# A change to a kernel

A Trainium2 kernel in raw Bass. Each change is traced through the code before it is run; then its result is given, and at the end why.

## The inputs

From the reference program:

~~~python
kernel_name = 'mk_seq_preln_d1_jaxref_r8_6383b8'
~~~

The reference program's inputs, by name, type and shape:

~~~text
L0_attn_x: float32 [8, 512, 128]
L0_attn_Wq: float32 [128, 128]
L0_attn_bq: float32 [128]
L0_attn_Wk: float32 [128, 128]
L0_attn_bk: float32 [128]
L0_attn_Wv: float32 [128, 128]
L0_attn_bv: float32 [128]
L0_attn_q_scale: float32 [8]
L0_attn_q_bias: float32 [8]
L0_attn_k_scale: float32 [8]
L0_attn_k_bias: float32 [8]
L0_attn_v_scale: float32 [8]
L0_attn_v_bias: float32 [8]
L0_attn_Wo: float32 [128, 128]
L0_attn_bo: float32 [128]
L0_ffn_w_gate: int32 [384, 128]
L0_ffn_w_up: int32 [384, 128]
L0_ffn_w_down: int32 [128, 384]
~~~

## The kernel

This version passes the check below. Parts that the changes do not touch are left out, as marked.

~~~python
import numpy as np
import concourse.bass as bass
from concourse import mybir
from contextlib import ExitStack
F32 = mybir.dt.float32
F16 = mybir.dt.float16
I32 = mybir.dt.int32
ALU = mybir.AluOpType
ACT = mybir.ActivationFunctionType
AX = mybir.AxisListType
B, S, D = 8, 512, 128
NH, HD = 16, 8
HID = 384
P = 128
NT = S // P
NF = HID // P
NG = 4
NU = NG * NT
STRIP = 32
HC = HD + 1
NO = 2
SLOTS = 4
SHIFT_SLOT = SLOTS - 1
SHIFT_UNITS = (2.0 ** 15, 2.0 ** 5, 1.0)
SHIFTS = len(SHIFT_UNITS)
LN_EPS, HEAD_EPS = 1e-5, 1e-6
# ... lines 27 to 38 stand in the diff
        7: ["b_x2T"], 8: ["b_g0"], 9: ["b_u0"], 10: ["c_OT0", "b_g1"], 11: ["b_u1"],
# ... lines 40 to 53 stand in the diff
    def same_bank(p):
        return BANK[p] == BANK[piece]
# ... lines 56 to 72 left out
def wait_apart(eng, sem, value, passed):
    at_least(eng, sem, value)
    eng.sem_inc(passed, 1)
def build(nc, x_d, Wq_d, bq_d, Wk_d, bk_d, Wv_d, bv_d, qs_d, qb_d, ks_d, kb_d, vs_d, vb_d, Wo_d, bo_d,
          wg_d, wu_d, wd_d, parts_d, out_d):
    ctx = ExitStack()
    with ctx:
        def sb(name, shape, dt=F32):
            return ctx.enter_context(nc.sbuf_tensor(name, shape, dt))
        def ps(name, shape, dt=F32):
            return ctx.enter_context(nc.psum_tensor(name, shape, dt))
        def sem(name):
            return ctx.enter_context(nc.semaphore(name))
        ident = sb("ident", [P, P])
        wraw = sb("wraw", [P, 6, D])
        head_sum = sb("head_sum", [P, 6 * NH])
        wqkv = sb("wqkv", [P, 6, D])
        affine = sb("affine", [P, 6])
        q_aff = sb("q_aff", [P, 2])
# ... lines 92 to 96 left out
        wg_i = sb("wg_i", [P, NF, D], I32)
        wu_i = sb("wu_i", [P, NF, D], I32)
        wd_i = sb("wd_i", [P, NF, D], I32)
        wg_f = sb("wg_f", [P, NF, D])
        wu_f = sb("wu_f", [P, NF, D])
        wd_f = sb("wd_f", [P, NF, D])
# ... lines 103 to 105 left out
        neg_half = sb("neg_half", [P, NT])
        prm = sb("prm", [P, 4, HD])
# ... lines 108 to 127 stand in the diff
        shift_pick = sb("shift_pick", [P, HD])
# ... lines 129 to 134 stand in the diff
        rs1 = sb("rs1", [P, NT])
        xn = sb("xn", [P, NT, D])
        xnT = sb("xnT", [P, S])
# ... lines 138 to 143 left out
        hv = sb("hv", [P, 3, NT, NH])
        hy = sb("hy", [P, 3, NT, NH])
# ... lines 146 to 148 left out
        parts = sb("parts", [P, 2, 2, S], F16)
        qst = sb("qst", [P, NG, S], F16)
        kst = sb("kst", [P, NG, S], F16)
        vaug = sb("vaug", [P, NT, NH, STRIP])
# ... lines 153 to 155 left out
        on = sb("on", [P, NT, D])
# ... lines 157 to 172 left out
        y = sb("y", [P, NT, D])
        scores = ps("scores", [P, 4, S])
# ... lines 175 to 182 stand in the diff
        parts_stored = sem("parts_stored")
        stackA_loaded = sem("stackA_loaded")
# ... lines 185 to 188 left out
        passed = sem("passed")
        filled = sem("filled")
# ... lines 191 to 196 stand in the diff
        bo2_done = sem("bo2_done")
        wT_filled = sem("wT_filled")
        wT_copied = sem("wT_copied")
        bound_step = sem("bound_step")
        flag_ready = sem("flag_ready")
        shift_step = sem("shift_step")
        shift_filled = sem("shift_filled")
        shift_stored = sem("shift_stored")
# ... lines 205 to 210 stand in the diff
        rs1_done = sem("rs1_done")
        xn_done = sem("xn_done")
        xT_filled = sem("xT_filled")
        xnT_done = sem("xnT_done")
# ... lines 215 to 223 left out
        hv_done = sem("hv_done")
        hv_v_done = sem("hv_v_done")
        seed_done = sem("seed_done")
        newton = sem("newton")
        rsqrt_done = sem("rsqrt_done")
# ... lines 229 to 231 left out
        part_done = sem("part_done")
# ... lines 233 to 269 left out
        read_out.update({f"g{j}": (ga_done, NF, j) for j in range(NF)})
        read_out.update({f"u{j}": (h_done, NF, j) for j in range(NF)})
# ... lines 272 to 278 stand in the diff
        x2Ts = [side[:, 2, :], oacc[:, :]]
        last_gates = [scores[:, j, :] for j in range(NF)]
        last_ups = [scores[:, 3, :], side[:, 0, :], side[:, 1, :]]
        last_downs = [oacc[:, 0:D], side[:, 2, 0:D], scores[:, 0, 0:D], scores[:, 1, 0:D]]
# ... lines 283 to 294 stand in the diff
                    wait_apart(sp, stackB_loaded, 16 * STACK_DMAS * b, passed)
                for part, places in enumerate(PLACES):
                    wait_apart(sp, part_done, 2 * b + part + 1, passed)
                    for which, slot, step, n in places:
                        src = parts[:, part:part + 1, which, :]
# ... lines 300 to 305 stand in the diff
                for which, stack in ((0, qst), (1, kst)):
                    src = parts_d[which].rearrange("(c q) r s -> (q r) c s", c=NG)
                    sp.dma_start(stack[:, 2 * half:2 * half + 2, :], src[:, 2 * half:2 * half + 2, :])\
                      .then_inc(loaded, 16)
            def load_res(b):
                wait_apart(sp, xbo_done, b, passed)
                sp.dma_start(x_res[:, :, :], x_t[b, :, :, :]).then_inc(xres_loaded, 16)
            def store_out(b):
                wait_apart(sp, y_done, b + 1, passed)
                sp.dma_start(out_t[b, :, :, :], y[:, :, :]).then_inc(out_stored, 16)
            def shift_rows(i):
                sp.wait_ge(mx_part_done, SHIFTS * (i + 1))
# ... lines 318 to 321 left out
                sp.wait_ge(maxes_stored, 16 * NH * (i + 1))
                sp.dma_start(qst[:, :, :], parts_d[0].rearrange("(c q) r s -> (q r) c s", c=NG)).then_inc(shift_loaded, 16)
                sp.wait_ge(shift_loaded, 16 * (i + 1))
# ... lines 325 to 343 stand in the diff
            load_res(0)
# ... lines 345 to 353 stand in the diff
            def turn(i, phase):
                load_stack(i, 1, stackB_loaded)
# ... lines 356 to 378 left out
        def _(pool):
# ... lines 380 to 395 left out
            def residual(b):
                pool.wait_ge(xres_loaded, 16 * (b + 1))
                at_least(pool, x2_done, b)
                pool.tensor_tensor(out=x_bo[:, :, :], in0=x_res[:, :, :],
# ... lines 400 to 411 stand in the diff
                    .then_inc(shift_step, 1)
                pool.wait_ge(shift_step, 1)
# ... lines 414 to 426 left out
                pool.wait_ge(shift_step, 8)
                pool.tensor_tensor(out=shift_col[:, 0:1], in0=shift_col[:, 0:1], in1=shift_col[:, 2:3], op=ALU.add)\
# ... lines 429 to 437 stand in the diff
                if "a" in PHASES[phase]:
                    v_squares(i + 1)
                if "b" in PHASES[phase]:
# ... lines 441 to 446 stand in the diff
            turn(B - 2, "near")
            turn(B - 1, "last")
# ... lines 449 to 452 left out
        def _(act):
            for k, src in enumerate((Wq_d, Wk_d, Wv_d)):
# ... lines 455 to 464 stand in the diff
            def copy_o(b, o):
                act.wait_ge(pv_done, NU * b + NU // NO * (o + 1))
                at_least(act, OT_filled, NO * b + o)
                act.activation(osb[:, :], oacc[:, :], ACT.Copy).then_inc(osb_done, 1)
# ... lines 469 to 488 stand in the diff
                    kt = u % NT
                    at_least(act, pv_done, NU * i + u - NT + 1)
                    for c in range(2):
                        act.wait_ge(qk_done, 2 * NU * i + 2 * u + c + 1)
                        act.activation(probs[:, kt, 2 * c:2 * c + 2, :], scores[:, 2 * c:2 * c + 2, :], ACT.Exp,
                                       scale=unscale[:, 0:1].bitcast(F32)).then_inc(exp_done, 1)
                        if c == 0 and u == NU // NO + 1:
# ... lines 496 to 502 stand in the diff
                        tanh(i - 1, j, side[:, BANK[f"b_g{j}"], :])
            turn(0, "first")
# ... lines 505 to 509 left out
            act.wait_ge(pv_done, NU * B)
# ... lines 511 to 516 left out
        def _(pe):
            pe.wait_ge(filled, 3)
            for _ in range(WARM_UP):
                pe.matmul(scores[:, 3, 0:P], ident[:, :], ident[:, :], start=True, stop=True)
            def prepare_later_weights():
                for m, w in enumerate((wg_f, wu_f, wd_f)):
                    pe.wait_ge(ints_floated, m + 1)
# ... lines 524 to 530 stand in the diff
                    done, per_sequence, place = read_out[p[2:]]
                    at_least(pe, done, per_sequence * b + place + 1)
                return side[:, BANK[piece], :]
            def transposes(dst, src, tiles=range(NT)):
                for k, t in enumerate(tiles):
                    last = pe.transpose(dst[:, k * P:(k + 1) * P], src(t), ident[:, :])
                return last
            def strips(out, weights, moving, start=True, stop=True):
                for c in range(NG):
                    cols = slice(STRIP * c, STRIP * (c + 1))
                    last = pe.matmul(out[cols, :], weights[:, cols], moving, start=start, stop=stop)
# ... lines 542 to 607 left out
            def row_max_scores(i):
# ... lines 609 to 616 left out
                wait_apart(pe, mx_taken, NH * NT * (i + 1), passed)
                pe.transpose(scores[0:NH * NT, 0, 0:P], mx[:, :, :], ident[:, :]).then_inc(mxT_filled, 1)
                pe.wait_ge(shift_loaded, 16 * (i + 1))
# ... lines 620 to 642 stand in the diff
                        piece(name, i, [] if name in SECOND_HALVES else occupants_before(phase, i, name))
                    if u >= 1 or phase != "first":
# ... lines 645 to 683 left out
            for j in range(NF):
                pe.wait_ge(h_done, NF * (B - 1) + j + 1)
                for t in range(NT):
                    down = pe.matmul(last_downs[t], hT[:, j, t * P:(t + 1) * P], wdT[:, j, :],
                                     start=(j == 0), stop=(j == NF - 1))
                    if j == NF - 1:
# ... lines 690 to 709 stand in the diff
                dve.wait_ge(bo2_filled, 1)
                dve.tensor_tensor(out=bo2_row[:, :], in0=scores[:, 3, 0:D], in1=bo_row[:, :], op=ALU.add)\
                   .then_inc(bo2_done, 1)
            def score_bound():
                steps = [0]
                def link(ins):
                    steps[0] += 1
                    ins.then_inc(bound_step, 1)
                    dve.wait_ge(bound_step, steps[0])
                dve.wait_ge(prm_loaded, 64)
# ... lines 720 to 722 left out
                link(dve.scalar_tensor_tensor(out=bnd[:, 4:6], in0=bnd[:, 0:2], scalar=float(HD), in1=bnd[:, 2:4],
                                              op0=ALU.mult, op1=ALU.add))
# ... lines 725 to 757 stand in the diff
                    dve.bn_stats(stats[:, t, :], src[:, t, :]).then_inc(stats_done, 1)
                for t in tiles:
                    wait_apart(dve, stats_done, NT * b + t + 1, passed)
                    dve.bn_aggr(mv[:, t, :], stats[:, t, :]).then_inc(mv_done, 1)
            def norm_apply(b, src, dst, mv, rs, rs_done, done, half=None):
                tiles, n = (range(NT), 0) if half is None else (half_tiles[half], half)
                dve.wait_ge(rs_done, b + 1 + n)
# ... lines 765 to 774 stand in the diff
                   .then_inc(xnT_done, 1)
            def centred(b, w):
                name, sem_f = (("e_q", q_filled), ("e_k", k_filled))[w]
                dve.wait_ge(sem_f, b + 1)
                dve.tensor_tensor(out=qk_c[:, w, :, :],
                                  in0=side[:, BANK[name], :].rearrange("p (t d) -> p t d", t=NT),
                                  in1=wqkv[:, 3 + w, :].unsqueeze(1).broadcast_to((P, NT, D)), op=ALU.add)\
                   .then_inc(qkc_done, 1)
            def centred_v(b):
                dve.wait_ge(v_filled, b + 1)
                at_least(dve, vaugB_done, b)
                dve.tensor_tensor(out=v_c[:, :, :],
                                  in0=side[:, BANK["a_v"], :].rearrange("p (t d) -> p t d", t=NT),
                                  in1=wqkv[:, 5, :].unsqueeze(1).broadcast_to((P, NT, D)), op=ALU.add)\
                   .then_inc(vc_done, 1)
            def sums_v(b):
                dve.wait_ge(vsq_done, b + 1)
                dve.reduce_sum(v_sum[:, :], v_sq[:, :, :].rearrange("p t (h d) -> p (t h) d", d=HD), AX.X)\
                   .then_inc(vsum_done, 1)
                dve.wait_ge(vsum_done, b + 1)
                dve.tensor_scalar(hv[:, 2, :, :].rearrange("p t h -> p (t h)"), v_sum[:, :], 1.0 / HD, HEAD_EPS,
                                  ALU.mult, ALU.add).then_inc(hv_v_done, 1)
            def sums_qk(b):
                dve.wait_ge(qksq_done, 2 * (b + 1))
                dve.reduce_sum(qk_sum[:, :], qk_sq[:, :, :, :].rearrange("p w t (h d) -> p (w t h) d", d=HD), AX.X)\
                   .then_inc(qksum_done, 1)
# ... lines 801 to 832 stand in the diff
                                      in1=hy[:, w, :, :].rearrange("p t h -> p (t h)").unsqueeze(2)
                                      .broadcast_to((P, NT * NH, HD)), op=ALU.mult).then_inc(qkn_done, 1)
            def affined(b, w):
                name = ("a_rq", "a_rk")[w]
                dve.wait_ge(r_filled, 2 * b + w + 1)
                sc, bi = ((q_aff[:, 0:1], q_aff[:, 1:2]), (k_aff[:, 0:1], k_aff[:, 1:2]))[w]
                dve.tensor_scalar(qk_f[:, w, :], side[:, BANK[name], :], sc, bi, ALU.mult, ALU.add).then_inc(qkf_done, 1)
            def first_part(b):
                at_least(dve, parts_stored, 16 * PART_DMAS * b)
                dve.wait_ge(qkf_done, 2 * (b + 1))
                dve.tensor_copy(parts[:, 0, :, :], qk_f[:, :, :]).then_inc(part_done, 1)
            def second_part(b):
                dve.wait_ge(part_done, 2 * b + 1)
                dve.tensor_tensor(out=parts[:, 1, :, :], in0=qk_f[:, :, :], in1=parts[:, 0, :, :], op=ALU.subtract)\
                   .then_inc(part_done, 1)
# ... lines 848 to 854 stand in the diff
                    last = dve.tensor_tensor(out=vaug[:, :, hs, HC * k:HC * k + HD], in0=v,
                                             in1=hy[:, 2, :, hs].unsqueeze(3).broadcast_to((P, NT, NG, HD)),
                                             op=ALU.mult)
                last.then_inc(vaugA_done if half == 0 else vaugB_done, 1)
            def divide(b, half):
# ... lines 860 to 864 left out
                for k in range(2):
                    last = dve.reciprocal(rinv[:, k, :, :], o[:, :, :, HC * k + HD])
# ... lines 867 to 909 left out
            def row_maxima(i):
# ... lines 911 to 918 left out
                dve.tensor_scalar(mx_parts[:, 0, :], top, 1.0 / SHIFT_UNITS[0], None, ALU.mult).then_inc(mx_part_done, 1)
                dve.wait_ge(mx_part_done, n + 1)
                dve.scalar_tensor_tensor(out=mx_rest[:, :], in0=mx_parts[:, 0, :], scalar=-SHIFT_UNITS[0], in1=top,
                                         op0=ALU.mult, op1=ALU.add).then_inc(mx_rest_done, 1)
# ... lines 923 to 925 left out
                dve.wait_ge(mx_part_done, n + 2)
# ... lines 927 to 969 stand in the diff
                    fill_v(i, 1)
# ... lines 971 to 997 left out
                if behind:
# ... lines 999 to 1013 stand in the diff
                    silu_up(i - 1, 2)
# ... lines 1015 to 1080 left out
    parts = nc.dram_tensor("parts_dram", (2, P, SLOTS, S), F16, kind="Internal").ap()
# ... lines 1082 to 1085 left out
~~~

## The check

Each version is built for the chip and then run in the instruction-level simulator with its race detector on. The run must end, and the outputs must be finite and agree with the reference within bounds. A version can fail by a data race, a semaphore race, a deadlock, NaN or inf, wrong values, a read of memory that it has not written, or a refusal by the build. The simulator fills memory that was never written with NaN and refuses most reads of bytes that still belong to an earlier tile. The race detector takes semaphore waits and drains, with what follows from them, as order. Queue order serves between TensorE's matmuls and transposes, except in the row-tile case below; on another engine it does not order a compute instruction's write after an earlier compute instruction's read, whatever the distance. It also counts as data races, when nothing orders them, two engines on one PSUM bank and 32-partition quadrant, reads included; two matmuls from different row tiles of one tiling mode into one bank and quadrant; and two Pool instructions in which different Q7 cores both read or both write the same 16 partitions, the cores being counted from each operand's start partition. A wait on an engine's compute instruction covers its earlier compute instructions. Most reads of SBUF or PSUM bytes last written under another tensor's name are refused, padding included.

## Change 1, to the kernel above

~~~diff
--- before.py
+++ after.py
@@ -27,12 +27,11 @@
 W_SCALE = float(np.float32(1.0 / 127.0))
 SCORE_BOUND = 60.0
 RSQRT_SEED = float(0x5F3759DF)
-EXPONENT = 0x7F800000
 UNIT = float(1 << 23)
 BIAS = 127
 TOP = 12
 PLACES = [[(0, 0, 1, 2), (1, 0, 2, 2)], [(0, 2, 1, 1), (1, 1, 1, 1)]]
-WARM_UP = 10
+WARM_UP = 18
 STACK_DMAS = 2
 PART_DMAS = sum(len(p) for p in PLACES)
 SIDE = {0: ["a_v"], 1: ["a_rq"], 2: ["b_OT1", "a_rk"], 3: ["b_onT", "e_xT"], 4: ["b_Wo"], 5: ["e_q"], 6: ["e_k"],
@@ -40,14 +39,18 @@
         12: ["b_g2"], 13: ["b_u2"], 14: ["b_d0"], 15: ["b_d1"]}
 BANK = {"a_v": 1, "a_rq": 2, "b_OT1": 0, "a_rk": 1, "b_onT": 2, "e_xT": 0, "b_Wo": 1, "e_q": 2, "e_k": 0, "b_x2T": 1,
         "b_g0": 2, "b_u0": 0, "c_OT0": 2, "b_g1": 1, "b_u1": 0, "b_g2": 1, "b_u2": 2, "b_d0": 0}
+FIRST_SIDE = {1: ["f_xT"], 2: ["f_q"], 3: ["f_k"], 4: ["a_v"], 6: ["e_xT"], 8: ["a_rq"], 9: ["a_rk", "e_q"], 10: ["e_k"],
+              11: ["c_OT0"]}
+BANK.update({"f_xT": 0, "f_q": 2, "f_k": 0})
 SECOND_HALVES = {"b_d1": "b_d0"}
-SIDE_ORDER = [p for u in range(NU) for p in SIDE.get(u, []) if p not in SECOND_HALVES]
-PHASES = {"first": "ace", "loop": "abce", "near": "abc", "last": "bc"}
-TURNS_AHEAD = {"e": 2, "a": 1, "c": 0, "b": -1}
-PROLOGUE = [("e_xT", -2), ("a_v", -1), ("e_q", -2), ("e_k", -2), ("a_rq", -1), ("a_rk", -1),
-            ("e_xT", -1), ("e_q", -1), ("e_k", -1)]
+PHASES = {"first": "face", "loop": "abce", "near": "abc", "last": "bc"}
+TURNS_AHEAD = {"e": 2, "f": 1, "a": 1, "c": 0, "b": -1}
+PROLOGUE = [("e_xT", -2), ("e_q", -2), ("e_k", -2), ("a_v", -1), ("a_rq", -1), ("a_rk", -1)]
+def slots_of(phase):
+    return FIRST_SIDE if phase == "first" else SIDE
 def pieces_of(phase):
-    return [p for p in SIDE_ORDER if p[0] in PHASES[phase]]
+    return [p for u in range(NU) for p in slots_of(phase).get(u, [])
+            if p[0] in PHASES[phase] and p not in SECOND_HALVES]
 def sequence_of(piece, i):
     return i + TURNS_AHEAD[piece[0]]
 def occupants_before(phase, i, piece):
@@ -108,20 +111,21 @@
         prm2 = sb("prm2", [P, 4, HD])
         bnd = sb("bnd", [P, 8])
         flag = sb("flag", [P, 1], I32)
+        prm_sq = sb("prm_sq", [P, 4, HD])
         size = sb("size", [P, 2, HD])
-        expo = sb("expo", [P, 2, HD], I32)
+        expo = sb("expo", [P, 2, HD])
         expo_sum = sb("expo_sum", [P, HD])
-        expo_top = sb("expo_top", [P, 1])
-        top_half = sb("top_half", [P, 1])
-        joint_raw = sb("joint_raw", [P, 1], I32)
+        expo_top = sb("expo_top", [P, 4])
         joint = sb("joint", [P, 1], I32)
         unscale = sb("unscale", [P, 1], I32)
         aff2 = sb("aff2", [P, 4])
         aff_size = sb("aff_size", [P, 2])
-        aff_expo = sb("aff_expo", [P, 2], I32)
+        aff_expo = sb("aff_expo", [P, 2])
         expo_gap = sb("expo_gap", [P, 1])
         joint_half = sb("joint_half", [P, 1])
-        factor_raw = sb("factor_raw", [P, 1], I32)
+        expo_fit = sb("expo_fit", [P, 1])
+        q_expo = sb("q_expo", [P, 1], I32)
+        k_expo = sb("k_expo", [P, 3])
         factors = sb("factors", [P, 2], I32)
         k_aff = sb("k_aff", [P, 2])
         shift_four = sb("shift_four", [P, NH // 2, HD])
@@ -129,6 +133,7 @@
         shift_col = sb("shift_col", [P, 3])
         shift_fill = sb("shift_fill", [P, 2, S], F16)
         x_in = sb("x_in", [P, NT, D])
+        x_in1 = sb("x_in1", [P, NT, D])
         stats1 = sb("stats1", [P, NT, 6])
         mv1 = sb("mv1", [P, NT, 2])
         ve1 = sb("ve1", [P, NT])
@@ -175,8 +180,11 @@
         oacc = ps("oacc", [P, S])
         side = ps("side", [P, 3, S])
         w_loaded = sem("w_loaded")
+        b_loaded = sem("b_loaded")
+        group_loaded = sem("group_loaded")
         prm_loaded = sem("prm_loaded")
         wi_loaded = sem("wi_loaded")
+        qk_aff_loaded = sem("qk_aff_loaded")
         aux_loaded = sem("aux_loaded")
         x_loaded = sem("x_loaded")
         xres_loaded = sem("xres_loaded")
@@ -191,6 +199,7 @@
         consts = sem("consts")
         head_sums_done = sem("head_sums_done")
         w_centred = sem("w_centred")
+        squares_own = sem("squares_own")
         small_done = sem("small_done")
         ints_floated = sem("ints_floated")
         bo2_filled = sem("bo2_filled")
@@ -205,6 +214,7 @@
         shift_cleared = sem("shift_cleared")
         size_step = sem("size_step")
         unscale_done = sem("unscale_done")
+        qk_aff_done = sem("qk_aff_done")
         stats1_done = sem("stats1_done")
         mv1_done = sem("mv1_done")
         ve1_done = sem("ve1_done")
@@ -272,7 +282,7 @@
         x_t = x_d.rearrange("b (p t) d -> b p t d", t=NT)
         out_t = out_d.rearrange("b (p t) d -> b p t d", t=NT)
         head_vec = [qs_d, qb_d, ks_d, kb_d, vs_d, vb_d]
-        N_W, N_AUX = 3 + 3, 6 + 2
+        N_W, N_QK_AFF, N_AUX = 3, 4, 2 + 2
         OTs = [side[:, 1, :], side[:, 0, :]]
         onTs = [scores[:, 1, :], scores[:, 2, :]]
         Wos = [scores[:, 0, :], scores[:, 3, :]]
@@ -283,12 +293,25 @@
         HALF_TILES = NT // 2
         half_cols = [slice(0, S // 2), slice(S // 2, S)]
         half_tiles = [range(0, HALF_TILES), range(HALF_TILES, NT)]
+        def store_own_parts(eng, which):
+            for part, places in enumerate(PLACES):
+                eng.wait_ge(part_done, part + 1)
+                for w, slot, step, n in places:
+                    if w == which:
+                        src = parts[:, part:part + 1, which, :]
+                        eng.dma_start(parts_d[which, :, slot:slot + step * (n - 1) + 1:step, :],
+                                      src if n == 1 else src.broadcast_to((P, n, S))).then_inc(parts_stored, 16)
+        def load_first_groups(eng, which, stack):
+            eng.wait_ge(parts_stored, 16 * PART_DMAS)
+            src = parts_d[which].rearrange("(c q) r s -> (q r) c s", c=NG)
+            for g, loaded in ((0, group_loaded), (1, stackA_loaded)):
+                eng.dma_start(stack[:, g, :], src[:, g, :]).then_inc(loaded, 16)
         block = ctx.enter_context(nc.Block())
         @block.sync
         def _(sp):
             def load_x(b):
                 if not (isinstance(b, int) and b == 0):
-                    wait_apart(sp, xn_done, NT * b, passed)
+                    wait_apart(sp, xn_done, NT * (1 if isinstance(b, int) and b == 2 else b), passed)
                 sp.dma_start(x_in[:, :, :], x_t[b, :, :, :]).then_inc(x_loaded, 16)
             def store_parts(b):
                 if not (isinstance(b, int) and b == 0):
@@ -300,6 +323,8 @@
                         sp.dma_start(parts_d[which, :, slot:slot + step * (n - 1) + 1:step, :],
                                      src if n == 1 else src.broadcast_to((P, n, S))).then_inc(parts_stored, 16)
             def load_stack(b, half, loaded):
+                if isinstance(b, int) and b == 0:
+                    assert half == 1
                 wait_apart(sp, parts_stored, 16 * PART_DMAS * (b + 1), passed)
                 if not (isinstance(b, int) and b == 0):
                     wait_apart(sp, qk_done, 2 * NU * b - (NU if half == 0 else 0), passed)
@@ -325,19 +350,22 @@
                 sp.dma_start(parts_d[0, :, SHIFT_SLOT, :], shift_fill[:, 0, :]).then_inc(shift_cleared, 16)
                 wait_apart(sp, shift_cleared, 16 * (i + 1), passed)
             load_x(0)
-            sp.wait_ge(w_loaded, 16 * N_W)
+            for k, src in enumerate(head_vec[:4]):
+                sp.dma_start(prm[:, k, :], src.rearrange("(a n) -> a n", a=1).broadcast_to((P, HD)))\
+                  .then_inc(prm_loaded, 16)
+            def load_affine(k, loaded):
+                sp.dma_start(affine[:, k:k + 1],
+                             head_vec[k].rearrange("(a d b) -> a d b", a=1, b=1).broadcast_to((NH, HD, 1)))\
+                  .then_inc(loaded, 16)
+            for k in range(4):
+                load_affine(k, qk_aff_loaded)
+            sp.dma_start(x_in1[:, :, :], x_t[1, :, :, :]).then_inc(x_loaded, 16)
             for dst, src in ((wg_i, wg_d.rearrange("(j p) d -> p j d", p=P)),
                              (wu_i, wu_d.rearrange("(j p) d -> p j d", p=P)),
                              (wd_i, wd_d.rearrange("p (j h) -> p j h", j=NF))):
                 sp.dma_start(dst[:, :, :], src).then_inc(wi_loaded, 16)
-            load_x(1)
-            for k, src in enumerate(head_vec[:4]):
-                sp.dma_start(prm[:, k, :], src.rearrange("(a n) -> a n", a=1).broadcast_to((P, HD)))\
-                  .then_inc(prm_loaded, 16)
-            for k, src in enumerate(head_vec):
-                sp.dma_start(affine[:, k:k + 1],
-                             src.rearrange("(a d b) -> a d b", a=1, b=1).broadcast_to((NH, HD, 1)))\
-                  .then_inc(aux_loaded, 16)
+            for k in range(4, 6):
+                load_affine(k, aux_loaded)
             sp.dma_start(wo_raw[:, :], Wo_d).then_inc(aux_loaded, 16)
             sp.dma_start(bo_row[:, :], bo_d.rearrange("(a n) -> a n", a=1).broadcast_to((P, D)))\
               .then_inc(aux_loaded, 16)
@@ -345,9 +373,9 @@
             sp.wait_ge(shift_filled, 2)
             for which in range(2):
                 sp.dma_start(parts_d[which, :, SHIFT_SLOT, :], shift_fill[:, which, :]).then_inc(shift_stored, 16)
-            store_parts(0)
+            store_own_parts(sp, 0)
             sp.wait_ge(shift_stored, 32)
-            load_stack(0, 0, stackA_loaded)
+            load_first_groups(sp, 0, qst)
             load_x(2)
             sp.wait_ge(flag_ready, 1)
             needs_max = sp.value_load(flag[0:1, 0:1], min_val=0, max_val=1)
@@ -400,12 +428,44 @@
                                    in1=bo2_row[:, :].unsqueeze(1).broadcast_to((P, NT, D)), op=ALU.add)\
                     .then_inc(xbo_done, 1)
             norm_power(0, mv1, ve1, rs1, mv1_done, ve1_done, rs1_done)
-            pool.memset(vaug[:, :, :, :], 0.0).then_inc(filled, 1)
-            pool.wait_ge(filled, 4)
-            for k in range(2):
-                ones = vaug[:, :, :, HC * k + HD].rearrange("p t (o k j) -> p k (t o) j", k=2, j=NG)[:, k, :, :]
-                pool.memset(ones, 1.0).then_inc(consts, 1)
             pool.memset(shift_fill[:, 0, :], 0.0).then_inc(shift_filled, 1)
+            def factors_of_scores():
+                steps = [0]
+                def link(ins):
+                    steps[0] += 1
+                    ins.then_inc(size_step, 1)
+                    pool.wait_ge(size_step, steps[0])
+                pool.wait_ge(prm_loaded, 64)
+                link(pool.tensor_tensor(out=prm_sq[:, :, :], in0=prm[:, :, :], in1=prm[:, :, :], op=ALU.mult))
+                link(pool.tensor_tensor(out=size[:, :, :], in0=prm_sq[:, 0:4:2, :], in1=prm_sq[:, 1:4:2, :], op=ALU.add))
+                link(pool.tensor_scalar(expo[:, :, :], size[:, :, :].bitcast(I32), 1.0 / UNIT, None, ALU.mult))
+                link(pool.tensor_tensor(out=expo_sum[:, :], in0=expo[:, 0, :], in1=expo[:, 1, :], op=ALU.add))
+                one = [expo_sum[:, d:d + 1] for d in range(HD)]
+                link(pool.tensor_scalar(expo_top[:, 0:1], one[0], one[1], one[2], ALU.max, ALU.max))
+                link(pool.tensor_scalar(expo_top[:, 1:2], expo_top[:, 0:1], one[3], one[4], ALU.max, ALU.max))
+                link(pool.tensor_scalar(expo_top[:, 2:3], expo_top[:, 1:2], one[5], one[6], ALU.max, ALU.max))
+                link(pool.tensor_scalar(expo_top[:, 3:4], expo_top[:, 2:3], one[7], 102.0, ALU.max, ALU.max))
+                link(pool.tensor_scalar(joint[:, :], expo_top[:, 3:4], -0.5, float(2 * TOP + 2 * BIAS),
+                                        ALU.mult, ALU.add))
+                pool.tensor_scalar(unscale[:, :], joint[:, :], -UNIT, 2 * BIAS * UNIT, ALU.mult, ALU.add)\
+                    .then_inc(unscale_done, 1)
+                pool.wait_ge(qk_aff_loaded, 16 * N_QK_AFF)
+                link(pool.tensor_tensor(out=aff2[:, :], in0=affine[:, 0:4], in1=affine[:, 0:4], op=ALU.mult))
+                link(pool.tensor_tensor(out=aff_size[:, :], in0=aff2[:, 0:4:2], in1=aff2[:, 1:4:2], op=ALU.add))
+                link(pool.tensor_scalar(aff_expo[:, :], aff_size[:, :].bitcast(I32), 0.25 / UNIT, None, ALU.mult))
+                link(pool.tensor_tensor(out=expo_gap[:, :], in0=aff_expo[:, 1:2], in1=aff_expo[:, 0:1], op=ALU.subtract))
+                link(pool.tensor_scalar(joint_half[:, :], joint[:, :], 0.5, 0.5 * BIAS, ALU.mult, ALU.add))
+                link(pool.tensor_tensor(out=expo_fit[:, :], in0=expo_gap[:, :], in1=joint_half[:, :], op=ALU.add))
+                link(pool.tensor_scalar(q_expo[:, :], expo_fit[:, :], 1.0, None, ALU.mult))
+                link(pool.tensor_scalar(factors[:, 0:1], q_expo[:, :], UNIT, None, ALU.mult))
+                link(pool.tensor_scalar(k_expo[:, 0:1], q_expo[:, :], -1.0, float(BIAS), ALU.mult, ALU.add))
+                link(pool.tensor_scalar(k_expo[:, 1:2], joint[:, :], 1.0, None, ALU.mult))
+                link(pool.tensor_tensor(out=k_expo[:, 2:3], in0=k_expo[:, 0:1], in1=k_expo[:, 1:2], op=ALU.add))
+                link(pool.tensor_scalar(factors[:, 1:2], k_expo[:, 2:3], UNIT, None, ALU.mult))
+                pool.tensor_scalar(q_aff[:, :], affine[:, 0:2], factors[:, 0:1].bitcast(F32), HD ** -0.5,
+                                   ALU.mult, ALU.mult).then_inc(qk_aff_done, 1)
+                pool.tensor_scalar(k_aff[:, :], affine[:, 2:4], factors[:, 1:2].bitcast(F32), None, ALU.mult)\
+                    .then_inc(qk_aff_done, 1)
             def shift_units():
                 rows = ident[:, :].rearrange("p (h d) -> p h d", d=HD)
                 pool.tensor_tensor(out=shift_four[:, :, :], in0=rows[:, 0:8, :], in1=rows[:, 8:16, :], op=ALU.add)\
@@ -429,9 +489,15 @@
                     .then_inc(shift_step, 1)
                 pool.wait_ge(shift_step, 9)
                 pool.tensor_copy(shift_fill[:, 1, :], shift_col[:, 0:1].broadcast_to((P, S))).then_inc(shift_filled, 1)
+            factors_of_scores()
             shift_units()
+            pool.wait_ge(xn_done, NT)
+            pool.memset(vaug[:, :, :, :], 0.0).then_inc(filled, 1)
+            pool.wait_ge(filled, 4)
+            for k in range(2):
+                ones = vaug[:, :, :, HC * k + HD].rearrange("p t (o k j) -> p k (t o) j", k=2, j=NG)[:, k, :, :]
+                pool.memset(ones, 1.0).then_inc(consts, 1)
             norm_power(1, mv1, ve1, rs1, mv1_done, ve1_done, rs1_done)
-            pool.wait_ge(bo2_done, 1)
             def turn(i, phase):
                 if "e" in PHASES[phase]:
                     norm_power(i + 2, mv1, ve1, rs1, mv1_done, ve1_done, rs1_done)
@@ -441,6 +507,7 @@
                     residual(i - 1)
                     norm_power(i - 1, mv2, ve2, rs2, mv2_done, ve2_done, rs2_done)
             turn(0, "first")
+            pool.wait_ge(bo2_done, 1)
             turn(1, "loop")
             with pool.Fori(2, B - 2) as i:
                 turn(i, "loop")
@@ -455,10 +522,11 @@
                 act.dma_start(wraw[:, k, :], src).then_inc(w_loaded, 16)
             for k, src in enumerate((bq_d, bk_d, bv_d)):
                 act.dma_start(wraw[:, 3 + k, :], src.rearrange("(a n) -> a n", a=1).broadcast_to((P, D)))\
-                   .then_inc(w_loaded, 16)
-            act.wait_ge(wi_loaded, 48)
-            for dst, src, factor in ((wg_f, wg_i, W_SCALE), (wu_f, wu_i, W_SCALE), (wd_f, wd_i, W_SCALE / 2)):
-                act.activation(dst[:, :, :], src[:, :, :], ACT.Copy, scale=factor).then_inc(ints_floated, 1)
+                   .then_inc(b_loaded, 16)
+            def floats():
+                act.wait_ge(wi_loaded, 48)
+                for dst, src, factor in ((wg_f, wg_i, W_SCALE), (wu_f, wu_i, W_SCALE), (wd_f, wd_i, W_SCALE / 2)):
+                    act.activation(dst[:, :, :], src[:, :, :], ACT.Copy, scale=factor).then_inc(ints_floated, 1)
             def tanh(b, j, gate):
                 act.wait_ge(g_filled, NF * b + j + 1)
                 act.activation(th[:, j, :], gate, ACT.Tanh, scale=0.5).then_inc(tanh_done, 1)
@@ -469,20 +537,21 @@
             def square(b, w):
                 act.wait_ge(qkc_done, 2 * b + w + 1)
                 act.activation(qk_sq[:, w, :, :], qk_c[:, w, :, :], ACT.Square).then_inc(qksq_done, 1)
+            square(0, 0)
+            square(0, 1)
             act.wait_ge(vc_done, 1)
             act.activation(v_sq[:, :, :], v_c[:, :, :], ACT.Square).then_inc(vsq_done, 1)
-            square(0, 0)
-            square(0, 1)
+            floats()
             for m, wT in enumerate((wgT, wuT, wdT)):
                 act.wait_ge(wT_filled, m + 1)
                 act.activation(wT[:, :, :], scores[:, m, 0:NF * P].rearrange("p (j d) -> p j d", j=NF), ACT.Copy)\
                    .then_inc(wT_copied, 1)
-            act.wait_ge(xT_filled, 2)
-            act.activation(xnT[:, :], side[:, BANK["e_xT"], :], ACT.Copy).then_inc(xnT_done, 1)
-            square(1, 0)
-            square(1, 1)
+            store_own_parts(act, 1)
+            act.wait_ge(shift_stored, 32)
+            load_first_groups(act, 1, kst)
             act.wait_ge(unscale_done, 1)
             SQUARES_AT = {6: 0, 7: 1}
+            FIRST_SQUARES_AT = {3: (1, 0), 4: (1, 1), 10: (2, 0), 11: (2, 1)}
             TANH_AT = {8: 0, 10: 1, 12: 2}
             def turn(i, phase):
                 for u in range(NU):
@@ -496,7 +565,9 @@
                             copy_o(i, 0)
                     if u == 0 and "b" in PHASES[phase]:
                         copy_o(i - 1, 1)
-                    if "e" in PHASES[phase] and u in SQUARES_AT:
+                    if phase == "first" and u in FIRST_SQUARES_AT:
+                        square(*FIRST_SQUARES_AT[u])
+                    if phase == "loop" and u in SQUARES_AT:
                         square(i + 2, SQUARES_AT[u])
                     if "b" in PHASES[phase] and u in TANH_AT:
                         j = TANH_AT[u]
@@ -524,7 +595,7 @@
                     for j in range(NF):
                         last = pe.transpose(scores[:, m, j * P:(j + 1) * P], w[:, j, :], ident[:, :])
                     last.then_inc(wT_filled, 1)
-                pe.wait_ge(small_done, 4)
+                pe.wait_ge(small_done, 2)
                 pe.matmul(scores[:, 3, 0:D], vb_rep[:, :], wo_raw[:, :], start=True, stop=True).then_inc(bo2_filled, 1)
             def bank_free(occupants, piece):
                 for p, b in occupants:
@@ -620,23 +691,29 @@
             for k, (name, turn_before) in enumerate(PROLOGUE):
                 if k == 1:
                     pe.wait_ge(w_centred, 1)
-                if name == "a_rq":
-                    prepare_later_weights()
                 piece(name, turn_before, occupant_in_prologue(k))
+            prepare_later_weights()
             pe.wait_ge(wT_copied, 3)
             pe.wait_ge(bo2_done, 1)
             pe.wait_ge(flag_ready, 1)
             needs_max = pe.value_load(flag[0:1, 0:1], min_val=0, max_val=1)
             def turn(i, phase):
-                pe.wait_ge(stackA_loaded, 16 * STACK_DMAS * (i + 1))
+                if phase == "first":
+                    pe.wait_ge(group_loaded, 32)
+                else:
+                    pe.wait_ge(stackA_loaded, 16 * STACK_DMAS * (i + 1))
                 with pe.If(needs_max > 0):
+                    if phase == "first":
+                        pe.wait_ge(stackA_loaded, 16 * STACK_DMAS)
                     pe.wait_ge(stackB_loaded, 16 * STACK_DMAS * (i + 1))
                     at_least(pe, exp_done, 2 * NU * i)
                     row_max_scores(i)
                 for u in range(NU):
+                    if phase == "first" and u == NT:
+                        pe.wait_ge(stackA_loaded, 16 * STACK_DMAS)
                     if u == NU // 2:
                         pe.wait_ge(stackB_loaded, 16 * STACK_DMAS * (i + 1))
-                    todo = [p for p in SIDE[u] if p[0] in PHASES[phase]]
+                    todo = [p for p in slots_of(phase).get(u, []) if p[0] in PHASES[phase]]
                     scores_of(i, u, 0)
                     scores_of(i, u, 1)
                     for name in todo:
@@ -690,20 +767,21 @@
                         down.then_inc(d_filled, 1)
         @block.vector
         def _(dve):
+            def centre(rows, loaded, n, k):
+                dve.wait_ge(loaded, 16 * n)
+                heads = wraw[:, rows, :].rearrange("p k (h d) -> p (k h) d", d=HD)
+                sums = head_sum[:, 3 * NH * k:3 * NH * (k + 1)]
+                dve.reduce_sum(sums, heads, AX.X).then_inc(head_sums_done, 1)
+                dve.wait_ge(head_sums_done, k + 1)
+                dve.scalar_tensor_tensor(out=wqkv[:, rows, :].rearrange("p k (h d) -> p (k h) d", d=HD),
+                                         in0=sums.unsqueeze(2).broadcast_to((P, 3 * NH, HD)),
+                                         scalar=-1.0 / HD, in1=heads, op0=ALU.mult, op1=ALU.add).then_inc(w_centred, 1)
             def centre_weights():
-                dve.wait_ge(w_loaded, 16 * N_W)
-                heads = wraw[:, :, :].rearrange("p k (h d) -> p (k h) d", d=HD)
-                dve.reduce_sum(head_sum[:, :], heads, AX.X).then_inc(head_sums_done, 1)
-                dve.wait_ge(head_sums_done, 1)
-                dve.scalar_tensor_tensor(out=wqkv[:, :, :].rearrange("p k (h d) -> p (k h) d", d=HD),
-                                         in0=head_sum[:, :].unsqueeze(2).broadcast_to((P, 6 * NH, HD)),
-                                         scalar=-1.0 / HD, in1=heads, op0=ALU.mult, op1=ALU.add).then_inc(w_centred, 1)
+                centre(slice(0, 3), w_loaded, N_W, 0)
+            def centre_biases():
+                centre(slice(3, 6), b_loaded, 3, 1)
             def prepare_small():
                 dve.wait_ge(aux_loaded, 16 * N_AUX)
-                dve.tensor_scalar(q_aff[:, :], affine[:, 0:2], factors[:, 0:1].bitcast(F32), HD ** -0.5,
-                                  ALU.mult, ALU.mult).then_inc(small_done, 1)
-                dve.tensor_scalar(k_aff[:, :], affine[:, 2:4], factors[:, 1:2].bitcast(F32), None, ALU.mult)\
-                   .then_inc(small_done, 1)
                 dve.tensor_copy(vb_rep[:, :], affine[:, 5:6].broadcast_to((P, P))).then_inc(small_done, 1)
                 dve.tensor_scalar(wo[:, :], wo_raw[:, :], affine[:, 4:5], None, ALU.mult).then_inc(small_done, 1)
             def output_bias():
@@ -725,33 +803,6 @@
                 link(dve.tensor_tensor(out=bnd[:, 6:7], in0=bnd[:, 4:5], in1=bnd[:, 5:6], op=ALU.mult))
                 link(dve.tensor_scalar(bnd[:, 7:8], bnd[:, 6:7], SCORE_BOUND ** 2 * HD / 4, -1.0, ALU.is_le, ALU.mult))
                 dve.tensor_scalar(flag[:, :], bnd[:, 7:8], 1.0, None, ALU.add).then_inc(flag_ready, 1)
-            def score_factors():
-                steps = [0]
-                def link(ins):
-                    steps[0] += 1
-                    ins.then_inc(size_step, 1)
-                    dve.wait_ge(size_step, steps[0])
-                dve.wait_ge(bound_step, 1)
-                link(dve.tensor_tensor(out=size[:, :, :], in0=prm2[:, 0:4:2, :], in1=prm2[:, 1:4:2, :], op=ALU.add))
-                link(dve.tensor_scalar(expo[:, :, :], size[:, :, :].bitcast(I32), EXPONENT, None, ALU.bitwise_and))
-                link(dve.tensor_tensor(out=expo_sum[:, :], in0=expo[:, 0, :], in1=expo[:, 1, :], op=ALU.add))
-                link(dve.reduce_max(expo_top[:, :], expo_sum[:, :], AX.X))
-                link(dve.tensor_scalar(top_half[:, :], expo_top[:, :], 102 * UNIT, -0.5, ALU.max, ALU.mult))
-                link(dve.tensor_scalar(joint_raw[:, :], top_half[:, :], (2 * TOP + 2 * BIAS) * UNIT, None, ALU.add))
-                link(dve.tensor_scalar(joint[:, :], joint_raw[:, :], EXPONENT, None, ALU.bitwise_and))
-                dve.tensor_scalar(unscale[:, :], joint[:, :], -1.0, 2 * BIAS * UNIT, ALU.mult, ALU.add)\
-                   .then_inc(unscale_done, 1)
-                dve.wait_ge(aux_loaded, 16 * N_AUX)
-                link(dve.tensor_tensor(out=aff2[:, :], in0=affine[:, 0:4], in1=affine[:, 0:4], op=ALU.mult))
-                link(dve.tensor_tensor(out=aff_size[:, :], in0=aff2[:, 0:4:2], in1=aff2[:, 1:4:2], op=ALU.add))
-                link(dve.tensor_scalar(aff_expo[:, :], aff_size[:, :].bitcast(I32), EXPONENT, None, ALU.bitwise_and))
-                link(dve.tensor_tensor(out=expo_gap[:, :], in0=aff_expo[:, 1:2], in1=aff_expo[:, 0:1], op=ALU.subtract))
-                link(dve.tensor_scalar(joint_half[:, :], joint[:, :], 0.5, 0.5 * BIAS * UNIT, ALU.mult, ALU.add))
-                link(dve.scalar_tensor_tensor(out=factor_raw[:, :], in0=expo_gap[:, :], scalar=0.25,
-                                              in1=joint_half[:, :], op0=ALU.mult, op1=ALU.add))
-                link(dve.tensor_scalar(factors[:, 0:1], factor_raw[:, :], EXPONENT, None, ALU.bitwise_and))
-                link(dve.scalar_tensor_tensor(out=factors[:, 1:2], in0=joint[:, :], scalar=BIAS * UNIT,
-                                              in1=factors[:, 0:1], op0=ALU.add, op1=ALU.subtract))
             def norm_stats(b, src, stats, mv, src_ready, stats_done, mv_done, tiles=range(NT)):
                 src_ready()
                 for t in tiles:
@@ -765,10 +816,12 @@
                 for t in tiles:
                     dve.tensor_scalar(dst[:, t, :], src[:, t, :], mv[:, t, 0:1], rs[:, t:t + 1],
                                       ALU.subtract, ALU.mult).then_inc(done, 1)
+            def x_source(b):
+                return x_in1 if isinstance(b, int) and b == 1 else x_in
             def ln1_stats(b):
-                norm_stats(b, x_in, stats1, mv1, lambda: dve.wait_ge(x_loaded, 16 * (b + 1)), stats1_done, mv1_done)
+                norm_stats(b, x_source(b), stats1, mv1, lambda: dve.wait_ge(x_loaded, 16 * (b + 1)), stats1_done, mv1_done)
             def ln1_apply(b):
-                norm_apply(b, x_in, xn, mv1, rs1, rs1_done, xn_done)
+                norm_apply(b, x_source(b), xn, mv1, rs1, rs1_done, xn_done)
             def copy_xT(b):
                 dve.wait_ge(xT_filled, b + 1)
                 dve.tensor_copy(xnT[:, :], side[:, BANK["e_xT"], :])\
@@ -801,32 +854,31 @@
                 dve.wait_ge(qksum_done, b + 1)
                 dve.tensor_scalar(hv[:, 0:2, :, :].rearrange("p w t h -> p (w t h)"), qk_sum[:, :], 1.0 / HD, HEAD_EPS,
                                   ALU.mult, ALU.add).then_inc(hv_done, 1)
-            def variances(b, v_ready, with_qk=True):
-                if with_qk:
-                    dve.wait_ge(hv_done, b + 1)
-                dve.wait_ge(hv_v_done, v_ready)
-                dve.tensor_scalar(hy[:, :, :, :].bitcast(I32), hv[:, :, :, :].bitcast(I32), -0.5, RSQRT_SEED,
-                                  ALU.mult, ALU.add).then_inc(seed_done, 1)
-                dve.wait_ge(seed_done, b + 1)
-                newton_step(b, 0)
+            n_qk = 2 * NT * NH
             v_all, y_all, t_all = (z[:, :, :, :].rearrange("p w t h -> p (w t h)") for z in (hv, hy, ht))
-            def newton_step(b, k):
+            RUN_OF_QK, RUN_OF_V = slice(0, n_qk), slice(n_qk, n_qk + NT * NH)
+            def newton_step(run, k, cols):
                 def step(ins, n):
                     ins.then_inc(newton, 1)
-                    dve.wait_ge(newton, 8 * b + 3 * k + n)
-                step(dve.tensor_tensor(out=t_all, in0=y_all, in1=y_all, op=ALU.mult), 1)
-                step(dve.scalar_tensor_tensor(out=t_all, in0=t_all, scalar=-0.5, in1=v_all,
-                                              op0=ALU.mult, op1=ALU.mult), 2)
+                    dve.wait_ge(newton, 8 * run + 3 * k + n)
+                v, y, t = v_all[:, cols], y_all[:, cols], t_all[:, cols]
+                step(dve.tensor_tensor(out=t, in0=y, in1=y, op=ALU.mult), 1)
+                step(dve.scalar_tensor_tensor(out=t, in0=t, scalar=-0.5, in1=v, op0=ALU.mult, op1=ALU.mult), 2)
+                last = dve.scalar_tensor_tensor(out=y, in0=t, scalar=1.5, in1=y, op0=ALU.add, op1=ALU.mult)
                 if k < 2:
-                    step(dve.scalar_tensor_tensor(out=y_all, in0=t_all, scalar=1.5, in1=y_all,
-                                                  op0=ALU.add, op1=ALU.mult), 3)
-            def rsqrt_end(b):
-                newton_step(b, 1)
-                newton_step(b, 2)
-                dve.scalar_tensor_tensor(out=y_all, in0=t_all, scalar=1.5, in1=y_all, op0=ALU.add, op1=ALU.mult)\
-                   .then_inc(rsqrt_done, 1)
+                    step(last, 3)
+                else:
+                    last.then_inc(rsqrt_done, 1)
+            def rsqrt_begin(run, cols=slice(0, n_qk + NT * NH)):
+                dve.tensor_scalar(y_all[:, cols].bitcast(I32), v_all[:, cols].bitcast(I32), -0.5, RSQRT_SEED,
+                                  ALU.mult, ALU.add).then_inc(seed_done, 1)
+                dve.wait_ge(seed_done, run + 1)
+                newton_step(run, 0, cols)
+            def rsqrt_end(run, cols=slice(0, n_qk + NT * NH)):
+                newton_step(run, 1, cols)
+                newton_step(run, 2, cols)
             def heads_normed(b):
-                dve.wait_ge(rsqrt_done, b + 1)
+                dve.wait_ge(rsqrt_done, 1 if isinstance(b, int) and b == 0 else b + 2)
                 for w in range(2):
                     dve.tensor_tensor(out=qk_n[:, w, :, :].rearrange("p t (h d) -> p (t h) d", d=HD),
                                       in0=qk_c[:, w, :, :].rearrange("p t (h d) -> p (t h) d", d=HD),
@@ -848,7 +900,7 @@
             def fill_v(b, half):
                 at_least(dve, pv_done, NU * b - (NU // 2 if half == 0 else 0))
                 if half == 0:
-                    dve.wait_ge(rsqrt_done, 1 if isinstance(b, int) and b == 0 else b + 2)
+                    dve.wait_ge(rsqrt_done, 2 if isinstance(b, int) and b == 0 else b + 3)
                 for k in range(2):
                     hs = slice(NG * (2 * half + k), NG * (2 * half + k + 1))
                     v = v_c[:, :, :].rearrange("p t (h d) -> p t h d", d=HD)[:, :, hs, :]
@@ -927,43 +979,71 @@
                 dve.scalar_tensor_tensor(out=mx_parts[:, 2, :], in0=mx_parts[:, 1, :], scalar=-SHIFT_UNITS[1],
                                          in1=mx_rest[:, :], op0=ALU.mult, op1=ALU.add).then_inc(mx_part_done, 1)
             ln1_stats(0)
+            centre_weights()
             ln1_apply(0)
-            centre_weights()
             copy_xT(0)
-            ln1_stats(1)
-            centred_v(0)
+            centre_biases()
+            dve.wait_ge(w_centred, 2)
             centred(0, 0)
             centred(0, 1)
-            score_bound()
-            score_factors()
-            sums_v(0)
+            centred_v(0)
             sums_qk(0)
-            variances(0, 1)
-            prepare_small()
-            rsqrt_end(0)
+            dve.wait_ge(hv_done, 1)
+            rsqrt_begin(0, RUN_OF_QK)
+            rsqrt_end(0, RUN_OF_QK)
             heads_normed(0)
-            ln1_apply(1)
-            dve.wait_ge(small_done, 4)
+            dve.wait_ge(qk_aff_done, 2)
             affined(0, 0)
             affined(0, 1)
             first_part(0)
             second_part(0)
-            output_bias()
+            score_bound()
+            ln1_stats(1)
+            prepare_small()
+            sums_v(0)
+            dve.wait_ge(hv_v_done, 1)
+            rsqrt_begin(1, RUN_OF_V)
+            rsqrt_end(1, RUN_OF_V)
             dve.wait_ge(consts, 2)
             fill_v(0, 0)
-            centred(1, 0)
-            centred(1, 1)
+            output_bias()
+            ln1_apply(1)
             fill_v(0, 1)
-            sums_qk(1)
-            variances(1, 1)
-            rsqrt_end(1)
-            heads_normed(1)
             dve.wait_ge(flag_ready, 1)
             needs_max = dve.value_load(flag[0:1, 0:1], min_val=0, max_val=1)
             def turn(i, phase):
                 early, ahead, behind = (k in PHASES[phase] for k in "eab")
                 with dve.If(needs_max > 0):
                     row_maxima(i)
+                if phase == "first":
+                    copy_xT(1)
+                    ln1_stats(2)
+                    centred(1, 0)
+                    centred(1, 1)
+                    ln1_apply(2)
+                    centred_v(1)
+                    sums_qk(1)
+                    dve.wait_ge(hv_done, 2)
+                    rsqrt_begin(2)
+                    rsqrt_end(2)
+                    heads_normed(1)
+                    copy_xT(2)
+                    affined(1, 0)
+                    affined(1, 1)
+                    first_part(1)
+                    centred(2, 0)
+                    second_part(1)
+                    centred(2, 1)
+                    sums_v(1)
+                    divide(0, 0)
+                    sums_qk(2)
+                    dve.wait_ge(hv_done, 3)
+                    dve.wait_ge(hv_v_done, 2)
+                    rsqrt_begin(3)
+                    rsqrt_end(3)
+                    heads_normed(2)
+                    fill_v(1, 0)
+                    return
                 if early:
                     ln1_stats(i + 2)
                 if phase != "first":
@@ -999,15 +1079,18 @@
                     copy_x2T(i - 1)
                 if early:
                     sums_qk(i + 2)
+                if early:
+                    dve.wait_ge(hv_done, i + 3)
                 if ahead:
-                    variances(i + 2, i + 2, early)
+                    dve.wait_ge(hv_v_done, i + 2)
+                    rsqrt_begin(i + 3)
                 if behind:
                     silu_up(i - 1, 0)
                 divide(i, 0)
                 if behind:
                     silu_up(i - 1, 1)
                 if ahead:
-                    rsqrt_end(i + 2)
+                    rsqrt_end(i + 3)
                 if early:
                     heads_normed(i + 2)
                 if behind:
~~~

### Trace

1. Hunks in order.
 - Constants: `EXPONENT` removed, `WARM_UP` 18. `FIRST_SIDE`, phase letter `f`, banks for `f_xT`/`f_q`/`f_k`; `PROLOGUE` reduced to six pieces.
 - SBUF: `prm_sq`, `expo_fit`, `q_expo`, `k_expo`, `x_in1`; several small tiles become F32 or wider.
 - Semaphores: `b_loaded`, `group_loaded`, `qk_aff_loaded`, `qk_aff_done`, `squares_own`.
 - Helpers `store_own_parts`, `load_first_groups`; `load_x` waits differently for 2.
 - SP prologue: reordered; sequence 1 goes to `x_in1`, and the `w_loaded` wait goes.
 - Pool: the scale chain moves here; the `vaug` fill is later; the `bo2_done` wait moves after turn 0.
 - ACT: `floats()` later, squares reordered, K-side parts stored and loaded, `FIRST_SQUARES_AT`.
 - PE: `small_done` 2, split stack waits, slots by phase.
 - DVE: weights and biases centred apart, rsqrt runs renumbered, own body for turn 0.

2. Scale chain on Pool. Are bits still right without masks? `expo` is the float bit pattern over 2^23. `joint` and `q_expo` are I32, so they hold whole numbers. Q exponent field is q, K's is 127 - q + joint, so the product of scales is 2^(joint-127). `unscale` has field 254 - joint, so 2^(127-joint). The product is 1 whichever way the conversion rounds. (254 - joint)*2^23 is exact in fp32 and below 2^31 for ordinary sizes. Each step goes through `link`, and `qk_aff_done` 2 precedes `affined(0, 0)` on DVE. `affine` columns 0..3 are waited by 16*4; columns 4 and 5 go with `wo_raw` and `bo_row` to `aux_loaded`, which is N_AUX = 4. The counts match.

3. Centring. `w_loaded` now has three increments (48), `b_loaded` three (48). `head_sum` halves are columns 0..47 and 48..95. PE waits `w_centred` 1 before its first projection; DVE waits 2 before `centred`. The rows of `wqkv` that each of them reads are written before those reads.

4. First parts. PLACES gives PART_DMAS = 4: two stores on SP (which = 0) and two on ACT (which = 1). Both issuers wait `parts_stored` 64 before reading back, a full total. `group_loaded` gets one load from each issuer and PE waits 32, again a total. `stackA_loaded` gets 32 from the g = 1 loads, and PE waits 32 at u == NT. Later `stackA` loads sit behind further waits. No partial wait appears here.

5. `x_loaded`. In the old code the load of sequence 1 was `load_x(1)`, holding `wait_apart(sp, xn_done, NT * b, passed)`. Thus it started only after `ln1_apply(0)`, which itself lay behind DVE's wait for 16. Only one x DMA was ever in flight. The new code issues `load_x(0)`, with no wait, then eight parameter DMAs, then `sp.dma_start(x_in1[:, :, :], x_t[1, :, :, :]).then_inc(x_loaded, 16)`. No SP wait stands between them.

6. Is the order closed by something else? The SP statements between are `prm` loads and `load_affine`, all plain `dma_start`. They order nothing. Being issued from one queue does not close it: the Trainium skill's DMA page says that completion is not FIFO per issuing engine, that two in-flight DMAs sharing a semaphore can pass a wait early, and asks for one semaphore per in-flight slot. DVE's first wait is `dve.wait_ge(x_loaded, 16 * (b + 1))` with b = 0, value 16. The increments available then are +16 of `x_in` and +16 of `x_in1`. Either, or a mixture of engine shares, can bring the count to 16. So DVE's `bn_stats` on `x_in` may run with part of `x_in` unlanded. This is a wait that different increments can meet.

7. Sequence 1 and 2. `ln1_stats(1)` waits 32. `load_x(2)` waits `xn_done` 4, meaning only that sequence 0 was applied; it increments the same semaphore. SP has no wait on `x_in1` arriving. Do `parts_stored` or `shift_stored`, waited by SP before `load_x(2)`, imply it? They follow sequence 0 through the prologue, and DVE's wait for 32 comes after `second_part(0)`, so they do not depend on that wait. Whether 32 can be met by loads 0 and 2 as well stays open here.

8. Remaining: rsqrt runs. Run 0 covers QK, run 1 V, run 2 sequence 1, run 3 sequence 2. `heads_normed(1)` waits `rsqrt_done` 3 and `heads_normed(2)` 4; `fill_v(0, 0)` waits 2 and `fill_v(1, 0)` 4. Turn 1 uses run 4, and `heads_normed(3)` waits 5. Turn 6 reaches run 9, and `fill_v(7, 0)` waits 10. `newton` rises by 8 per run, matching `8 * run`. Run 2 reads V columns of sequence 0, which were written; run 3 refreshes them after `hv_v_done` 2.

9. Turn 0 side banks. f_xT 0, f_q 2, f_k 0, a_v 1, e_xT 0, a_rq 2, a_rk 1, e_q 2, e_k 0, c_OT0 2. DVE consumes in the order copy_xT(1), centred(1, 0/1), centred_v(1), copy_xT(2), affined, centred(2, 0/1). That matches PE's emission order, so no cycle shows. The body of `occupants_before` is left out. ACT squares at u = 3, 4, 10, 11 follow f_q (2), f_k (3), e_q (9), e_k (10).

10. Buffer reuse. `mv1` is rewritten by `ln1_stats(2)` after `copy_xT(1)`, whose PE filling follows the second apply if, as expected, the transposes wait `xn_done`; those lines are left out. `x_in` is reloaded after `xn_done` 4, and `x_in1` is written once. `v_c` is guarded by `at_least(dve, vaugB_done, b)`.

11. Prologue cycle check. ACT `floats` follows `vc_done`; PE's later weights follow `floats`; `output_bias` follows PE, after `prepare_small` raised `small_done` to 2. Pool's `vaug` fill needs only `xn_done` 4 and its own chain, so `consts` 2 arrives. No hang is visible.

12. Weighing: the arithmetic, counts and banks traced hold. The one fault is `x_loaded`, shared by two concurrently outstanding loads while the consumer waits for the first alone. Nothing orders them, on any schedule, and it is met at the first DVE wait. The bytes read may also be unordered, but the ambiguous wait comes first. The forecast is a semaphore race.

Verdict before the run: it fails with a semaphore race (chance of passing: 17 in 100).

### Result

The version failed with a semaphore race.

~~~text
SemaphoreRace: SP (I-61) increments semaphore 107:x_loaded from 16 to 32 and is not ordered after DVE (I-4119)'s wait for it >= 16, which can be met by SP (I-52) (incremented it to 16) and also by this update: on hardware the wait may pass after either.
~~~

## Trying a fix

Steps 5 and 6 found this: `SP (I-61)` is the load of `x_in1`, `SP (I-52)` is `load_x(0)`, and `DVE (I-4119)` waits 107:x_loaded for 16. `x_in1` gets its own semaphore; later `x_loaded` counts then drop by one load.

~~~diff
--- before.py
+++ after.py
@@ -188,4 +188,5 @@
         aux_loaded = sem("aux_loaded")
         x_loaded = sem("x_loaded")
+        x1_loaded = sem("x1_loaded")
         xres_loaded = sem("xres_loaded")
         parts_stored = sem("parts_stored")
@@ -360,5 +361,5 @@
             for k in range(4):
                 load_affine(k, qk_aff_loaded)
-            sp.dma_start(x_in1[:, :, :], x_t[1, :, :, :]).then_inc(x_loaded, 16)
+            sp.dma_start(x_in1[:, :, :], x_t[1, :, :, :]).then_inc(x1_loaded, 16)
             for dst, src in ((wg_i, wg_d.rearrange("(j p) d -> p j d", p=P)),
                              (wu_i, wu_d.rearrange("(j p) d -> p j d", p=P)),
@@ -819,6 +820,11 @@
             def x_source(b):
                 return x_in1 if isinstance(b, int) and b == 1 else x_in
+            def x_ready(b):
+                if isinstance(b, int) and b == 1:
+                    dve.wait_ge(x1_loaded, 16)
+                else:
+                    dve.wait_ge(x_loaded, 16 * (1 if isinstance(b, int) and b == 0 else b))
             def ln1_stats(b):
-                norm_stats(b, x_source(b), stats1, mv1, lambda: dve.wait_ge(x_loaded, 16 * (b + 1)), stats1_done, mv1_done)
+                norm_stats(b, x_source(b), stats1, mv1, lambda: x_ready(b), stats1_done, mv1_done)
             def ln1_apply(b):
                 norm_apply(b, x_source(b), xn, mv1, rs1, rs1_done, xn_done)
~~~

`x_loaded` now rises only for `x_in`: 16 for sequence 0, 32 for sequence 2, then 16 * b. `load_x(2)` waits for `xn_done` 4, so its increment follows the wait for 16. `x1_loaded` has one load and one wait. The risks are a left-out wait on `x_loaded` with the old count, and a second fault in the large rewrite of turn 0 that the early stop hid. Chance of passing: 62 in 100.

The patched version passed the check.

On its inputs, the check found no semaphore or data race, deadlock or wrong value in the patched version; it was not run on a chip. The patch cures the fault and adds no wait: `x_in1` still loads while `x_in` may be in flight. It gives up no overlap and spends one more semaphore. That no left-out line needs the old count of `x_loaded` was a guess, which the pass supports.

## Why change 1 failed

For a wait for at least a count, an increment that it did not count, and that could help to meet it in a counted one's place, is safe only when ordered after the wait or after the increments that it counted. The load of `x_in1` was ordered after neither. The first half of that rule is in the message.

The trace in hindsight. The forecast was right, and step 6 decided it: one wait for 16, two unordered increments of 16. One clause is too wide: step 2 says that each step goes through `link`, but the writes of `unscale`, `q_aff` and `k_aff` raise `unscale_done` and `qk_aff_done` instead; the readers printed wait on those, so its conclusion stands. Step 7's open question, whether load 2 could help to meet the wait for 32, is not answered by the message; it does not arise in the patched version, since sequence 1 waits on `x1_loaded`. Step 11's arrival of `consts` leans on left-out lines, the other increments of `filled`, and steps 9 and 10 on left-out lines of `occupants_before` and of PE. The failing run does not settle them; the patch touches none of these places, and the patched version passed.

To carry over. When an increment loses the order that kept it behind an earlier wait on the same semaphore, check whether it is still ordered after that wait or after the increments which the wait counts. If it is neither, give it its own semaphore, or let the wait count it too: for DMAs in flight together, the Trainium skill's DMA page asks for one semaphore per in-flight slot.
